# A change to a kernel

A Trainium2 kernel in raw Bass. Each change is traced through the code before it is run; then its result is given, and at the end why.

## The inputs

The reference program's inputs, by name, type and shape:

~~~text
L0_attn_T: float32 [1, 4096, 256]
L0_attn_norm_scale: float32 [256]
L0_attn_in_w: float32 [512, 256]
L0_attn_in_b: float32 [512]
L0_attn_dw_w: float32 [256, 1, 3]
L0_attn_dw_b: float32 [256]
L0_attn_pw_w: float32 [256, 256]
L0_attn_pw_b: float32 [256]
L0_attn_f_win: float32 [64, 256]
L0_attn_f_wout: float32 [256, 64]
L0_attn_f_logA: float32 [64]
L0_attn_f_B: float32 [64]
L0_attn_f_C: float32 [64]
L0_attn_f_logdt: float32 []
L0_attn_b_win: float32 [64, 256]
L0_attn_b_wout: float32 [256, 64]
L0_attn_b_logA: float32 [64]
L0_attn_b_B: float32 [64]
L0_attn_b_C: float32 [64]
L0_attn_b_logdt: float32 []
L0_attn_out_w: float32 [256, 256]
L0_attn_out_b: float32 [256]
L0_ffn_Wg: float32 [256, 8]
L0_ffn_W11: float32 [8, 256, 512]
L0_ffn_W12: float32 [8, 256, 512]
L0_ffn_W2: float32 [8, 512, 256]
~~~

## The kernel

This version passes the check below. Parts that the changes do not touch are left out, as marked.

~~~python
from contextlib import ExitStack
import concourse.bass as bass
from concourse import mybir
F32 = mybir.dt.float32
F32R = mybir.dt.float32r
I32 = mybir.dt.int32
U32 = mybir.dt.uint32
BF16 = mybir.dt.bfloat16
ALU = mybir.AluOpType
ACT = mybir.ActivationFunctionType
AX = mybir.AxisListType
P = 128
L, D = 4096, 256
E, I, TOPK = 8, 512, 2
N = 64
DC, IC = D // P, I // P
# ... lines 17 to 20 left out
ET = L * TOPK // P + E - 1
# ... lines 22 to 29 left out
def build(nc, x, xt, wg, w11, w12, w2, in_x, in_gate, pw, wint, woutt, out_wt, out_b, cols, out):
    ctx = ExitStack()
    with ctx:
        def sb(name, shape, dt=F32):
            return ctx.enter_context(nc.sbuf_tensor(name, shape, dt))
        def sem(name):
            return ctx.enter_context(nc.semaphore(name))
# ... lines 37 to 39 left out
        w11_lo_dram = nc.dram_tensor("w11_lo_rows", [P, E * DC * I], F32, kind="Internal").ap()
        w12_lo_dram = nc.dram_tensor("w12_lo_rows", [P, E * DC * I], F32, kind="Internal").ap()
        w2_lo_dram = nc.dram_tensor("w2_lo_rows", [P, E * IC * D], F32, kind="Internal").ap()
        w11_hi = sb("w11_hi", [P, E * DC, I], F32R)
        w12_hi = sb("w12_hi", [P, E * DC, I], F32R)
# ... lines 45 to 47 left out
        w2_hi = sb("w2_hi", [P, E * IC, D], F32R)
        wg_sb = sb("wg_sb", [P, DC, E + 1])
        in_sb = sb("in_sb", [P, 2, DC * D])
        inx_sb, ing_sb = (in_sb[:, k, :].rearrange("p (c n) -> p c n", c=DC) for k in range(2))
# ... lines 52 to 60 left out
        before = sb("before", [P, P], BF16)[:]
# ... lines 62 to 71 left out
        with nc.sbuf_tensor("seq", [P, DC, L + 8], F32) as seq, nc.sbuf_tensor("gate", [P, DC, L], F32) as gate:
            pass
        lo_place = sb("w11_lo", [P, E * DC * I + DC * 8], F32R)
        w11_lo = lo_place[:, 0:E * DC * I].rearrange("p (k i) -> p k i", i=I)
        w12_lo = sb("w12_lo", [P, E * DC, I], F32R)[:]
        w11_raw = seq[:].rearrange("p h l -> p (h l)")[:, 0:E * DC * I].rearrange("p (k i) -> p k i", i=I)
        w12_raw = gate[:].rearrange("p h l -> p (h l)").rearrange("p (k i) -> p k i", i=I)
# ... lines 79 to 85 left out
        ft_lo = [sb(f"ft_lo{b}", [P, IC, P], F32R)[:] for b in range(2)]
        sg = [sb(f"sg{b}", [P, I])[:] for b in range(2)]
        fu = [sb(f"fu{b}", [P, I])[:] for b in range(2)]
        ft_hi = [sb(f"ft_hi{b}", [P, IC, P], F32R)[:] for b in range(2)]
        yb = [sb(f"yb{b}", [P, D])[:] for b in range(2)]
        lo2_place = sb("w2_lo", [P, 2 * IC * D + 8], F32R)
        w2_lo = lo2_place[:, 0:2 * IC * D].rearrange("p (c d) -> p c d", d=D)
# ... lines 93 to 97 left out
        tile_ends = sb("tile_ends", [P, E], I32)
# ... lines 99 to 124 left out
        xt_raw = [a[:, DC * I:DC * I + L] for a in (w11_flat, w12_flat)]
        pw_sb = w12_flat[:, DC * I + L:DC * I + L + DC * D].rearrange("p (c d) -> p c d", d=D)
# ... lines 127 to 154 left out
        route_mem = [route_buffers(a) for a in (work[:, 0:1024], in_sb[:].rearrange("p a n -> p (a n)"))]
# ... lines 156 to 165 left out
            n = 1
            for k in shape:
                n *= k
            v = flat[:, at:at + n // 2].bitcast(BF16)
            if len(shape) == 3:
                v = v.rearrange("p (a b c) -> p a b c", b=shape[1], c=shape[2])
            if len(shape) == 4:
                v = v.rearrange("p (a b c d) -> p a b c d", b=shape[1], c=shape[2], d=shape[3])
            return v
        chosen_sum, chosen_of = part16(1800, NQB + 1, E), part(1824, E)
        x_var, x_neg = part(1024, NT), part(1056, NT)
        rank, rank_up, whole = part(1088, NQ), part(1152, NQ), part(1216, NQ)
        first_of_q, picked_rank = part(1280, NQ), part(1344, TOPK, QB // TOPK, E)
        place_x, tile_x, first_16 = part16(1472, NQ), part16(1504, NQ), part16(1536, E)
        picked_first = part16(1540, TOPK, NT, E)
        at_place = [half_of(a, k, QB // TOPK, P, TOPK) for a, k in ((w11_flat, 5120), (w11_flat, 6144), (w12_flat, 6144), (w12_flat, 7168))]
        pair_tile_x = [part16(at, 2, QB // TOPK, ET, TOPK) for at in (4096, 4096 + 8 * ET * 2)]
        at_tile = [half_of(w11_flat, at, QB // TOPK, ET, TOPK) for at in (1024, 1024 + QB * ET // 2)]
        zeros = states[:, 0, 0:D]
        w2_stage = [in_sb[:, h, :] for h in range(2)]
        bank = [ctx.enter_context(nc.psum_tensor(f"bank{k}", [P, 512], F32)) for k in range(8)]
        ps_t = bank[0:2]
        ps_p = bank[2:6]
        ps_l = bank[6]
        ps_u = bank[7]
        ps_x, ps_f = bank[0], bank[1]
        ps_r = [bank[k][:, 0:G * (E + 1)].rearrange("p (t e) -> p t e", e=E + 1) for k in (6, 2)]
        ps_c, ps_w, ps_n, ps_k = bank[7], bank[3], bank[5], [bank[k][:, 0:QB // TOPK * E].rearrange("p (t e) -> p t e", e=E) for k in (7, 4)]
# ... lines 194 to 202 stand in the diff
        pads_out = sem("pads_out")
        w11_in, w12_in = sem("w11_in"), sem("w12_in")
        x_all_in = [sem(f"x_all_in{k}") for k in range(NCH)]
        xt_in = [sem(f"xt_in{k}") for k in range(NCH)]
        colsum_done, wg_ready, var_ready, neg_ready, ranks_x, first_step, by_p_ready, sums_ready, counted, placed = (
            sem(n) for n in ("colsum_done", "wg_ready", "var_ready", "neg_ready", "ranks_x", "first_step", "by_p_ready", "sums_ready", "counted", "placed"))
        hi11_ready, hi12_ready, lo11_ready, lo12_ready, lo_out, lo_in, xt_step = (sem(n) for n in ("hi11_ready", "hi12_ready", "lo11_ready", "lo12_ready", "lo_out", "lo_in", "xt_step"))
        x1_out = sem("x1_out")
        x_in = [sem(f"x_in{b}") for b in range(2)]
        x_out = [sem(f"x_out{b}") for b in range(2)]
        xn_out = [sem(f"xn_out{b}") for b in range(2)]
        ln_step, mv_ready, rstd_step, rstd_ready, norm_ready = (sem(n) for n in ("ln_step", "mv_ready", "rstd_step", "rstd_ready", "norm_ready"))
        tr_done, xnt_ready, logits_done, logits_copied = (sem(n) for n in ("tr_done", "xnt_ready", "logits_done", "logits_copied"))
        neg_mean, t_step = sem("neg_mean"), sem("t_step")
        kept, t_ready, res_step, res_ready = (sem(n) for n in ("kept", "t_ready", "res_step", "res_ready"))
        proj_done, xz_ready, states_in = sem("proj_done"), sem("xz_ready"), sem("states_in")
        u_done, u_ready, fwd_done = (sem(n) for n in ("u_done", "u_ready", "fwd_done"))
        bwd_done, y_done, yg_ready, o_done, x2_ready = (sem(n) for n in ("bwd_done", "y_done", "yg_ready", "o_done", "x2_ready"))
        route_step, route_exp, ranks_done, chosen_ready, order_ready, below_max, oh_ready, inv_used, inv_done, slots_ready, tiles_ready = (
            sem(n) for n in ("route_step", "route_exp", "ranks_done", "chosen_ready", "order_ready", "below_max", "oh_ready", "inv_used", "inv_done", "slots_ready", "tiles_ready"))
        gates_ready, gates_out, x_rstd = sem("gates_ready"), sem("gates_out"), sem("x_rstd")
        gates_here = [sem(f"gates_here{p}") for p in range(XG)]
        xg_in = [sem(f"xg_in{p}") for p in range(XG)]
        xg_tr, xt_ready, g_done, v_done, sg_ready, f_step, f_ready = (sem(n) for n in ("xg_tr", "xt_ready", "g_done", "v_done", "sg_ready", "f_step", "f_ready"))
        f_tr, ft_hi_ready, ft_ready, ye_done, ye_ready, added = (sem(n) for n in ("f_tr", "ft_hi_ready", "ft_ready", "ye_done", "ye_ready", "added"))
        block = ctx.enter_context(nc.Block())
        def rows(dram, c):
            return dram[bass.ds(c * CH, CH), :].rearrange("(j p) d -> p j d", p=P)
        GATHERS = [(ET - p + XG - 1) // XG for p in range(XG)]
        MIN_TILES = L * TOPK // P // E
        def load_up(q, j, e):
# ... lines 234 to 243 stand in the diff
        def _(sp):
            def load_x(k):
                sp.dma_start(x_all[:, k * G:(k + 1) * G, :], rows(x, k)).then_inc(x_all_in[k], 16)
            sp.dma_start(wg_sb[:, :, 0:E], wg.rearrange("(c p) e -> p c e", p=P)).then_inc(s_wg, 16)
            for k in range(NCH):
                sp.dma_start(xt_raw[0][:, k * CH:(k + 1) * CH], xt[0:P, k * CH:(k + 1) * CH]).then_inc(xt_in[k], 16)
                load_x(k)
            sp.dma_start(pw_sb, pw.rearrange("(c p) d -> p c d", p=P)).then_inc(s_setw, 16)
            sp.dma_start(wint_sb, wint.rearrange("(c p) n -> p c n", p=P)).then_inc(s_setw, 16)
            sp.dma_start(woutt_sb, woutt).then_inc(s_setw, 16)
            sp.wait_ge(const_ready, 1)
            for dram in (xn_dram, x1_dram, out):
                sp.dma_start(dram[L:ROWS, :], zeros).then_inc(pads_out, 16)
# ... lines 257 to 289 stand in the diff
            sp.dma_start(outb_sb[:], out_b.to_broadcast([P, D])).then_inc(s_attw, 16)
            sp.wait_ge(added, 16 * ET)
            for b in range(2):
                sp.dma_start(xin[b], rows(x1_dram, b)).then_inc(x_in[b], 16)
            with sp.Fori(0, NCH // 2 - 1) as j:
                for b in range(2):
                    sp.wait_ge(norm_ready, j * 2 + (NCH + b + 1))
                    sp.dma_start(xin[b], rows(x1_dram, j * 2 + b + 2)).then_inc(x_in[b], 16)
            for b in range(2):
                sp.wait_ge(norm_ready, 2 * NCH - 1 + b)
                sp.dma_start(xin[b], rows(x1_dram, NCH - 1 - b)).then_inc(x_in[b], 16)
            sp.wait_ge(res_step, 1)
            sp.dma_start(xin[0], rows(x1_dram, NCH - 3)).then_inc(x_in[0], 16)
            def store_x2(i, b, c, ahead):
                sp.wait_ge(x2_ready, i + 1)
                sp.dma_start(rows(out, c), x2[b]).then_inc(x_out[b], 16)
                if ahead is not None:
                    sp.wait_ge(res_step, i + 2)
                    sp.dma_start(xin[1 - b], rows(x1_dram, ahead)).then_inc(x_in[1 - b], 16)
                sp.wait_ge(norm_ready, i + (2 * NCH + 1))
                sp.dma_start(rows(xn_dram, c), xn[b]).then_inc(xn_out[b], 16)
            with sp.Fori(0, NCH // 2 - 2) as j:
                for b in range(2):
                    store_x2(j * 2 + b, b, j * -2 + (NCH - 1 - b), j * -2 + (NCH - 4 - b))
            store_x2(NCH - 4, 0, 3, 0)
            for i in range(NCH - 3, NCH):
                store_x2(i, i % 2, NCH - 1 - i, None)
            for b in range(2):
                sp.wait_ge(xn_out[b], 16 * NCH)
                sp.wait_ge(x_out[b], 16 * (NCH // 2))
            sp.wait_ge(states_in, NCH)
            sp.dma_start(w11_lo.bitcast(F32).rearrange("p k i -> p (k i)"), w11_lo_dram).then_inc(lo_in, 16)
# ... lines 322 to 328 stand in the diff
                sp.wait_ge(xn_out[b], 16 * NCH)
            sp.wait_ge(added, 2 * 16 * ET)
        @block.gpsimd
        def _(pool):
            step = 0
            def link(ins):
                nonlocal step
                step += 1
                ins.then_inc(pool_const, 1)
                pool.wait_ge(pool_const, step)
            nc.gpsimd.memset(zeros, 0.0)
            nc.gpsimd.memset(neg_half[:], -0.5)
            nc.gpsimd.memset(ln_eps[:], LN_EPS)
            nc.gpsimd.memset(ssm[:, ONE:ONE + 1], 1.0)
            link(nc.gpsimd.memset(ident[:], 0.0))
            nc.gpsimd.affine_select(out=ident[:], in_=ident[:], compare_op=ALU.not_equal, fill=1.0, base=0,
                                    pattern=[[-1, P]], channel_multiplier=1)
            nc.gpsimd.memset(ones, 1.0)
            nc.gpsimd.memset(ones_f, 1.0)
            link(nc.gpsimd.memset(before, 1.0))
            nc.gpsimd.affine_select(out=before, in_=before, compare_op=ALU.is_gt, fill=0.0, base=0, pattern=[[1, P]], channel_multiplier=-1)
            nc.gpsimd.iota(place_row, pattern=[[-1, P], [0, TOPK]], base=0, channel_multiplier=0, allow_small_or_imprecise_dtypes=True)
            nc.gpsimd.iota(e_row[:], pattern=[[1, E]], base=0, channel_multiplier=0, allow_small_or_imprecise_dtypes=True)
            nc.gpsimd.iota(pad_id[:], pattern=[[1, 1]], base=L + 1, channel_multiplier=1, allow_small_or_imprecise_dtypes=True)
            nc.gpsimd.iota(p_plus_1[:], pattern=[[1, 1]], base=1, channel_multiplier=1, allow_small_or_imprecise_dtypes=True)
            nc.gpsimd.iota(tile_of_q[:], pattern=[[1, NT], [0, TOPK]], base=0, channel_multiplier=0,
                           allow_small_or_imprecise_dtypes=True).then_inc(const_ready, 1)
            def rsqrt_x(k, b):
                pool.wait_ge(var_ready, k + 1)
                here = slice(k * G, (k + 1) * G)
# ... lines 359 to 369 left out
            def rsqrt_rms(i, b):
                k = i + NCH
                pool.wait_ge(mv_ready, i + 1)
                nc.gpsimd.tensor_copy(x1_mean[:, bass.ds(i * G, G)], mv[:, b, :, 0])
# ... lines 374 to 378 left out
                nc.gpsimd.tensor_tensor(x1_rstd[:, bass.ds(i * G, G)], vars_[:, b, 0, :], neg_half[:], ALU.pow).then_inc(kept, 1)
# ... lines 380 to 387 left out
            def experts(r):
                base = r * ET
                def gather(t):
                    if t >= XG:
                        pool.wait_ge(xg_tr, t + (base + 1 - XG))
                    nc.gpsimd.indirect_dma_start(xg[t % XG], None, xn_dram,
                                                 bass.IndirectOffsetOnAxis(ap=idx_i[:, t:t + 1], axis=0)).then_inc(xg_in[t % XG], 16)
                def gather_gates(t):
                    nc.gpsimd.indirect_dma_start(gates_in[:, t % XG * E:(t % XG + 1) * E], None, gates_dram,
                                                 bass.IndirectOffsetOnAxis(ap=idx_g[:, t:t + 1], axis=0)).then_inc(gates_here[t % XG], 16)
                def scatter(t):
# ... lines 399 to 403 left out
                    nc.gpsimd.indirect_dma_start(x1_dram if r == 0 else out, bass.IndirectOffsetOnAxis(ap=idx_i[:, t:t + 1], axis=0), yb[t % 2], None,
# ... lines 405 to 433 left out
            pool.wait_ge(s_attw, 64)
            for b in range(2):
                residual(b, 0, b)
            with pool.Fori(0, NCH // 2 - 1) as j:
                for b in range(2):
                    rsqrt_ln(j * 2 + (b + 2 * NCH), b)
                    residual(j * 2 + (b + 2), j + 1, b)
            for b in range(2):
                rsqrt_ln(3 * NCH - 2 + b, b)
            experts(1)
        @block.scalar
        def _(act):
            act.dma_start(col[:], cols).then_inc(s_cols, 16)
            for k in range(NCH):
                act.dma_start(xt_raw[1][:, k * CH:(k + 1) * CH], xt[P:D, k * CH:(k + 1) * CH]).then_inc(xt_in[k], 16)
            act.wait_ge(s_cols, 16)
            nc.scalar.activation(ssm[:, EXPA:EXPA + 1], col[:, C_LOGA:C_LOGA + 1], ACT.Exp).then_inc(ssm_exp, 1)
            nc.scalar.activation(ssm[:, DT:DT + 1], col[:, C_LOGDT:C_LOGDT + 1], ACT.Exp).then_inc(ssm_exp, 1)
            act.wait_ge(ssm_step, 2)
            nc.scalar.activation(ssm[:, ABAR:ABAR + 1], ssm[:, ADT:ADT + 1], ACT.Exp).then_inc(ssm_exp, 1)
            def rows_t(k, b):
                act.wait_ge(tr_done, k + 1 - NCH)
                for h in range(DC):
                    last = nc.scalar.activation(xnt[b][:, h, :], ps_t[h][:], ACT.Copy)
                last.then_inc(xnt_ready, 1)
            def logits_out(n, c):
                act.wait_ge(logits_done, n + 1)
# ... lines 461 to 507 stand in the diff
                load_table(ACT.Sigmoid)
            def tiles_by_p():
                for g in range(NQB):
                    act.wait_ge(oh_ready, g + 1)
                    if g >= 2:
# ... lines 513 to 519 stand in the diff
                    act.wait_ge(f_tr, t + (base + 1))
                    if not (isinstance(t, int) and t < 2):
                        act.wait_ge(ye_done, t + base)
                    nc.scalar.activation(ft_hi[p].rearrange("p c k -> p (c k)"), ps_f[:], ACT.Copy).then_inc(ft_hi_ready, 1)
                def output(t, h, q):
                    act.wait_ge(ye_done, t + (base + 2))
                    act.wait_ge(gates_here[q], (h + (r * GATHERS[q] + 1)) * 16)
                    if not (isinstance(t, int) and t < 2):
                        act.wait_ge(added, t * 16 + 16 * (base - 1))
                    both = act.value_load(eid[0:1, bass.ds(t + 2, 1)], min_val=0, max_val=E * E - 1)
                    j = (both >> (E - 1).bit_length()).with_bounds(min_val=0, max_val=E - 1)
                    e = act.value_load(order[0:1, bass.ds(j, 1)].bitcast(I32), min_val=0, max_val=E - 1)
                    nc.scalar.activation(yb[q % 2], ps_u[:, 0:D], ACT.Copy, scale=gates_in[:, bass.ds(e + q * E, 1)]).then_inc(ye_ready, 1)
                def tile(t, h, q):
                    p = q % 2
                    early = t if isinstance(t, int) else ET
                    act.wait_ge(g_done, t + (base + 1))
                    if early > 1:
                        act.wait_ge(f_step, t + (base - 1))
                    nc.scalar.activation(sg[p], ps_g[p][:], ACT.Sigmoid).then_inc(sg_ready, 1)
                    if early > 0:
                        hidden_high(t - 1, 1 - p)
                    if early > 1:
                        output(t - 2, h + (q - 2) // XG, (q - 2) % XG)
                act.wait_ge(slots_ready, r + 1)
                act.wait_ge(tiles_ready, r + 1)
                unrolled = ET if r == 0 else XG
                for t in range(unrolled):
# ... lines 548 to 582 left out
            def rows_high(i, b):
# ... lines 584 to 586 left out
                for h in range(DC):
                    last = nc.scalar.activation(xt1_hi[b][:, h, 1:CH + 1], ps_t1[b][h][:], ACT.Copy)
                last.then_inc(xnt_ready, 1)
            def gate_out(i):
                for jc in range(DC):
                    act.wait_ge(proj_done, i * DC + (jc + 1))
                    nc.scalar.activation(gate[:, jc, bass.ds(i * CH, CH)], ps_p[2 + jc][:], ACT.Sigmoid,
# ... lines 594 to 602 left out
            def take_states(i, b, c):
                nc.scalar.activation(states[:, b, :], seq[:, 0, bass.ds(c * CH + 1, CH)], ACT.Copy).then_inc(states_in, 1)
            def norm_t(i, m, b, c):
# ... lines 606 to 608 left out
                for t in range(G):
                    last = nc.scalar.activation(t_rows[b][:, t, :], xin[b][:, t, :], ACT.Identity, bias=x1_mean[:, bass.ds(c * G + t, 1)])
                last.then_inc(t_step, 1)
                act.wait_ge(t_step, i + 1)
                for t in range(G):
                    last = nc.scalar.activation(t_rows[b][:, t, :], t_rows[b][:, t, :], ACT.Copy, scale=x1_rstd[:, bass.ds(c * G + t, 1)])
# ... lines 615 to 647 left out
        def _(dve):
# ... lines 649 to 683 left out
            def ln_apply(k, b, src, which=0):
                dve.wait_ge(rstd_ready, k + 1)
                for t in range(G):
                    last = nc.vector.tensor_scalar(xn[b][:, t, :], src(t), mv[:, b, t, 0:1], rstd[:, b, which, t:t + 1], ALU.subtract, ALU.mult)
                last.then_inc(norm_ready, 1)
            link, at = chain(route_step, 0)
            def top2_x(k):
                vals, top_e, onehot, chosen, _ = route_mem[0]
                here = slice(k * G, (k + 1) * G)
# ... lines 693 to 711 left out
            def places_x(g):
                onehot = route_mem[0][2]
                n = QB // TOPK
                here, q = slice(g * n, (g + 1) * n), slice(g * QB, (g + 1) * QB)
# ... lines 716 to 721 left out
                link(nc.vector.scalar_tensor_tensor(place_x[:, q], rank_up[:, q], -up_to_tile, rank[:, q], ALU.add, ALU.subtract))
                nc.vector.tensor_tensor(at_place[g], place_row.unsqueeze(1).to_broadcast([P, n, P, TOPK]),
                                        place_x[:, q].rearrange("p (t k) -> p t k", k=TOPK).unsqueeze(2).to_broadcast([P, n, P, TOPK]), ALU.is_equal)
            def top2(r, t0, t1):
                vals, top_e, onehot, chosen, _ = route_mem[r]
                lg = logits[:]
                here = slice(t0, t1)
# ... lines 729 to 739 left out
            def counts(cnt):
                shift, tiles, sorted_, first = (small[:, at_:at_ + E] for at_ in (0, 8, 17, 25))
# ... lines 742 to 744 left out
            def ends_of(sorted_):
                ends, past = (small[:, at_:at_ + E] for at_ in (41, 49))
                link(nc.vector.tensor_tensor_scan(ends, ssm[:, ONE:ONE + 1].to_broadcast([P, E]), sorted_, 0.0, ALU.mult, ALU.add))
                link(nc.vector.tensor_scalar(past, ends, -1.0 / P, None, ALU.mult))
                nc.vector.tensor_scalar(tile_ends[:], ends, 1.0 / P, None, ALU.mult)
                link(nc.vector.tensor_tensor(past_end, place_row[:, 0:ET, 0:1].to_broadcast([P, ET, E - 1]),
                                             past[:, 0:E - 1].unsqueeze(1).to_broadcast([P, ET, E - 1]), ALU.is_le))
            def indices(r):
# ... lines 753 to 764 left out
                nc.vector.scalar_tensor_tensor(idx_g[:], inv_t, float(-NT), pad, ALU.add, ALU.add).then_inc(tiles_ready, 1)
            def router_x():
# ... lines 767 to 782 left out
                known = slice(0, NQ - QB)
                link(nc.vector.scalar_tensor_tensor(tile_x[:, known], whole[:, known], -1.0 / P, first_of_q[:, known], ALU.mult, ALU.add))
                n = QB // TOPK
                for g in range(NQB):
                    q = slice(g * QB, (g + 1) * QB)
# ... lines 788 to 798 left out
                link(nc.vector.tensor_tensor(lg, lg, vals[:, :, 0:1].to_broadcast([P, NT, E]), ALU.subtract))
# ... lines 800 to 802 left out
            def router():
# ... lines 804 to 807 left out
                nc.vector.tensor_tensor(lg, lg, vals[:, :, 0:1].to_broadcast([P, NT, E]), ALU.subtract).then_inc(below_max, 1)
# ... lines 809 to 823 left out
                link(nc.vector.tensor_scalar(shifted, slot, 0.5 - P / 2, up_to_tile, ALU.add, ALU.add))
                nc.vector.tensor_scalar(tile_q, shifted, -up_to_tile, -1.0 / P, ALU.add, ALU.mult)
                link(nc.vector.scalar_tensor_tensor(place_q, shifted, -up_to_tile, slot, ALU.add, ALU.subtract))
                for g in range(NQB):
                    b = g % 2
                    q = slice(g * QB, (g + 1) * QB)
                    across = lambda a, n: a[:, q].rearrange("p (t k) -> p t k", k=TOPK).unsqueeze(2).to_broadcast([P, QB // TOPK, n, TOPK])
                    rows_ = lambda n: place_row[:, 0:n, :].unsqueeze(1).to_broadcast([P, QB // TOPK, n, TOPK])
                    if g == 1:
                        for k in range(2):
                            dve.wait_ge(xn_out[k], 16 * (NCH // 2) * (r + 1))
                    if g >= 2:
                        dve.wait_ge(inv_used, r * (NQB - 1) + g - 1)
                    here, of_tile = pair_tile[b][:, 0], pair_tile[b][:, 1]
                    link(nc.vector.tensor_tensor(here, rows_(ET), across(tile_q, ET), ALU.is_equal))
                    nc.vector.tensor_tensor(pair_place[b], rows_(P), across(place_q, P), ALU.is_equal)
                    link(nc.vector.tensor_tensor(of_tile, here, across(tile_of_q[:], ET), ALU.mult))
                    nc.vector.tensor_scalar(here, here, p_plus_1[:], None, ALU.mult).then_inc(oh_ready, 1)
                ends_of(sorted_)
                indices(1)
            def gates(r):
                vals, top_e, onehot, chosen, sums = route_mem[r]
                lg = logits[:]
                total, of_top, divisor, share = (sums[:, k * NT:(k + 1) * NT] for k in range(4))
                dve.wait_ge(route_exp, r + 1)
                link(nc.vector.reduce_sum(total, lg, AX.X))
                link(nc.vector.tensor_tensor(lg, lg, chosen, ALU.mult))
                link(nc.vector.reduce_sum(of_top, lg, AX.X))
# ... lines 852 to 880 stand in the diff
                    dve.wait_ge(xg_tr, t + (base + 1))
                    hi, lo = (a[p].rearrange("p c k -> p (c k)") for a in (xt_hi, xt_lo))
                    nc.vector.tensor_copy(hi, ps_x[:, 0:D]).then_inc(xt_step, 1)
                    dve.wait_ge(xt_step, t + (base + 1))
                    nc.vector.tensor_tensor(lo, ps_x[:, 0:D], hi.bitcast(F32), ALU.subtract).then_inc(xt_ready, 1)
                def hidden_low(t, p):
                    dve.wait_ge(ft_hi_ready, t + (base + 1))
                    hi, lo = (a[p].rearrange("p c k -> p (c k)") for a in (ft_hi, ft_lo))
                    nc.vector.tensor_tensor(lo, ps_f[:], hi.bitcast(F32), ALU.subtract).then_inc(ft_ready, 1)
                def tile(t, p, first=False, last=False):
                    dve.wait_ge(sg_ready, t + (base + 1))
                    nc.vector.tensor_tensor(sg[p], sg[p], ps_g[p][:], ALU.mult).then_inc(f_step, 1)
                    if not last:
                        rows_in(t + 1, 1 - p)
                    if not first:
                        hidden_low(t - 1, 1 - p)
                    dve.wait_ge(f_step, t + (base + 1))
# ... lines 898 to 912 stand in the diff
                        weights_step(t)
                else:
                    rows_in(0, 0)
                    gates(1)
                    tile(0, 0, first=True)
                    with dve.Fori(0, ET // 2 - 1) as h:
                        tile(h * 2 + 1, 1)
                        tile(h * 2 + 2, 0)
                    tile(ET - 2, 1)
                    tile(ET - 1, 0, last=True)
                hidden_low(ET - 1, 0)
            dve.wait_ge(s_wg, 16)
            dve.wait_ge(colsum_done, 1)
            nc.vector.memset(wg_sb[:, :, E:E + 1], 1.0 / D)
            nc.vector.memset(chosen_sum[:, 0, :], 0.0)
            nc.vector.scalar_tensor_tensor(wg_sb[:, :, 0:E], ps_c[:, 0:E].unsqueeze(1).to_broadcast([P, DC, E]), -1.0 / D, wg_sb[:, :, 0:E],
                                           ALU.mult, ALU.add).then_inc(wg_ready, 1)
            ssm_vectors()
            for k in range(NCH):
                top2_x(k)
                if k % 2 == 1:
                    sum_chosen(k // 2)
                if k in (3, 5, 7):
                    places_x((k - 3) // 2)
            router_x()
            experts(0)
            def stats_x1(i, m, b):
# ... lines 940 to 945 left out
            def rows_low(i, b, last=False):
                dve.wait_ge(xnt_ready, i + 1)
                for h in range(DC):
                    ins = nc.vector.tensor_tensor(xt1_lo[b][:, h, 1:CH + 1], ps_t1[b][h][:], xt1_hi[b][:, h, 1:CH + 1].bitcast(F32), ALU.subtract)
# ... lines 950 to 961 left out
            def take_u(c, b):
                dve.wait_ge(u_done, c + 1)
                nc.vector.tensor_scalar(seq[:, 0, bass.ds(c * CH + 1, CH)], ps_u1[b][:], v(UALL), v(BBAR), ALU.add, ALU.mult).then_inc(u_ready, 1)
            def scan_forward(c):
                here = seq[0:N, 0, bass.ds(c * CH + 1, CH)]
                dve.wait_ge(u_ready, c + 1)
                dve.wait_ge(fwd_done, c + 1)
                nc.vector.tensor_tensor_scan(here, ssm[0:N, ABAR:ABAR + 1].to_broadcast([N, CH]), here,
                                             seq[0:N, 0, bass.ds(c * CH, 1)], ALU.mult, ALU.add).then_inc(fwd_done, 1)
            dve.wait_ge(lo_out, 32 * E)
# ... lines 972 to 981 left out
            dve.wait_ge(ye_done, ET + 1)
# ... lines 983 to 989 left out
            for c in range(DC):
                nc.vector.scalar_tensor_tensor(m_lo[:, :, c, :], maps[c], ns[c], m_hi[:, :, c, :].bitcast(F32), ALU.mult, ALU.subtract)
                nc.vector.scalar_tensor_tensor(gate_lo[:, c, :], ing_sb[:, c, :], ns[c], gate_hi[:, c, :].bitcast(F32), ALU.mult, ALU.subtract)
# ... lines 993 to 1028 left out
            def gate_y(i, c):
                dve.wait_ge(y_done, i + 1)
                for h in range(DC):
                    last = nc.vector.tensor_tensor(mix[:, h, :], gate[:, h, bass.ds(c * CH, CH)], ps_p[h][:], ALU.mult)
# ... lines 1033 to 1075 left out
        def _(pe):
# ... lines 1077 to 1124 left out
            def ranks_of(k):
# ... lines 1126 to 1136 left out
                for t in range(k * G, (k + 1) * G):
                    i = t % n
                    mm = nc.tensor.matmul(ps_k[g % 2][:, i, :], before, chosen[:, t, :], start=False, stop=(i == n - 1))
                    if t == 0:
                        mm.then_inc(ye_done, 1)
# ... lines 1142 to 1161 left out
            def experts(r):
# ... lines 1163 to 1168 left out
                def up(p, w_hi_sb, w_lo_sb, dst, e, done):
                    for c in range(DC):
                        of = lambda w: w[:, bass.ds(e * DC + c, 1), :].rearrange("p a i -> p (a i)")
# ... lines 1172 to 1176 left out
                def hidden_in(t, p):
# ... lines 1178 to 1180 left out
                    for c in range(IC):
                        last = nc.tensor.transpose(ps_f[:, c * P:(c + 1) * P], fu[p][:, c * P:(c + 1) * P], ident[:])
                    last.then_inc(f_tr, 1)
                def down(t, p, e):
                    pe.wait_ge(w2_lo_in, e * 16 + (16 + E * 16 * r))
# ... lines 1186 to 1188 left out
                        pe.wait_ge(ye_ready, t + base)
                    for c in range(IC):
                        hi = w2_hi[:, bass.ds(e * IC + c, 1), :].rearrange("p a d -> p (a d)")
                        lo = w2_lo[:, bass.ds((e & 1) * IC + c, 1), :].rearrange("p a d -> p (a d)")
                        parts = ((ft_hi, hi), (ft_hi, lo), (ft_lo, hi))
                        for n, (f, w) in enumerate(parts):
                            last = nc.tensor.matmul(ps_u[:, 0:D], f[p][:, c, :], w, start=(c == 0 and n == 0),
                                                    stop=(c == IC - 1 and n == len(parts) - 1))
                    last.then_inc(ye_done, 1)
                def experts_of(t):
                    both = pe.value_load(eid[0:1, bass.ds(t, 1)], min_val=0, max_val=E * E - 1)
                    return both & (E - 1), (both >> (E - 1).bit_length()).with_bounds(min_val=0, max_val=E - 1)
                def tile(t, h, q):
                    p = q % 2
                    e, e_before = experts_of(t)
                    early = t if isinstance(t, int) else ET
                    pe.wait_ge(xt_ready, t + (base + 1))
                    if r == 0 and early == 1:
                        pe.wait_ge(wct_ready, 1)
                    up(p, w11_hi, w11_lo, ps_g, e, g_done)
                    if early != ET - 1:
                        rows_in(h + (q + 1) // XG, (q + 1) % XG)
                    if early > 0:
                        hidden_in(t - 1, 1 - p)
                    up(p, w12_hi, w12_lo, ps_v, e, v_done)
                    if early > 1:
                        down(t - 2, p, e_before)
                pe.wait_ge(slots_ready, r + 1)
# ... lines 1217 to 1224 stand in the diff
                rows_in(0, 0)
                weights(0)
                for t in range(turn):
                    tile(t, t // XG, t % XG)
                with pe.Fori(0, E - 1) as j:
                    weights(j + 1)
                    for q in range(turn):
                        tile(j * turn + (q + turn), j * 2 + (2 + q // XG), q % XG)
                for t in range(E * turn, ET):
                    tile(t, t // XG, t % XG)
                hidden_in(ET - 1, (ET - 1) % 2)
                for t in range(ET - 2, ET):
                    down(t, t % 2, experts_of(t + 2)[1])
            pe.wait_ge(const_ready, 1)
            center()
            pe.wait_ge(wg_ready, 1)
            for k in range(NCH):
                logits_x(k)
                if k > 0:
                    ranks_of(k - 1)
            count()
            ranks_of(NCH - 1)
            fold()
            router(0)
            experts(0)
            pe.wait_ge(s_attw, 64)
            pe.wait_ge(tap_ready, 1)
            for c in range(DC):
# ... lines 1253 to 1351 left out
def kernel(**inputs):
# ... lines 1353 to 1363 left out
    arrays = {
        "x": f["T"].reshape(L, D), "xt": f["T"].reshape(L, D).T, "wg": a["ffn_Wg"], "w11": a["ffn_W11"], "w12": a["ffn_W12"], "w2": a["ffn_W2"],
# ... lines 1366 to 1376 left out
~~~

## The check

Each version is built for the chip and then run in the instruction-level simulator with its race detector on. The run must end, and the outputs must be finite and agree with the reference within bounds. A version can fail by a data race, a semaphore race, a deadlock, NaN or inf, wrong values, a read of memory that it has not written, or a refusal by the build. The simulator fills memory that was never written with NaN and refuses most reads of bytes that still belong to an earlier tile. The race detector takes semaphore waits and drains, with what follows from them, as order. Queue order serves between TensorE's matmuls and transposes, except in the row-tile case below; on another engine it does not order a compute instruction's write after an earlier compute instruction's read, whatever the distance. It also counts as data races, when nothing orders them, two engines on one PSUM bank and 32-partition quadrant, reads included; two matmuls from different row tiles of one tiling mode into one bank and quadrant; and two Pool instructions in which different Q7 cores both read or both write the same 16 partitions, the cores being counted from each operand's start partition. A wait on an engine's compute instruction covers its earlier compute instructions. Most reads of SBUF or PSUM bytes last written under another tensor's name are refused, padding included.

## Change 1, to the kernel above

~~~diff
--- before.py
+++ after.py
@@ -194,9 +194,9 @@
         ps_t1, ps_u1 = [bank[0:2], [bank[3], bank[6]]], [bank[7], bank[2]]
         ps_g, ps_v = bank[2:4], bank[4:6]
         s_cols, s_setw, s_wg, s_attw = (sem(n) for n in ("s_cols", "s_setw", "s_wg", "s_attw"))
-        s_w2 = [sem(f"s_w2_{b}") for b in range(2)]
+        w2_in, staged = sem("w2_in"), sem("staged")
         hi2_ready, lo2_ready, w2_lo_in = sem("hi2_ready"), sem("lo2_ready"), sem("w2_lo_in")
-        w2_lo_out = [sem(f"w2_lo_out{b}") for b in range(2)]
+        w2_lo_out = sem("w2_lo_out")
         tap_ready, m_done, m_step, m_ready, lo_step, xlo_ready = (sem(n) for n in ("tap_ready", "m_done", "m_step", "m_ready", "lo_step", "xlo_ready"))
         pool_const, const_ready = sem("pool_const"), sem("const_ready")
         ssm_exp, ssm_step, wct_done, wct_ready = (sem(n) for n in ("ssm_exp", "ssm_step", "wct_done", "wct_ready"))
@@ -234,10 +234,12 @@
             k = slice(j * DC, (j + 1) * DC)
             q.dma_start(w11_raw[:, k, :], w11[bass.ds(e, 1)].rearrange("e (c p) i -> p (e c) i", p=P)).then_inc(w11_in, 16)
             q.dma_start(w12_raw[:, k, :], w12[bass.ds(e, 1)].rearrange("e (c p) i -> p (e c) i", p=P)).then_inc(w12_in, 16)
-        def load_down(q, e):
-            for h in range(2):
-                q.dma_start(w2_stage[h].rearrange("p (c d) -> p c d", d=D),
-                            w2[bass.ds(e, 1)].rearrange("e (c p) d -> p (e c) d", p=P)[:, 2 * h:2 * h + 2, :]).then_inc(s_w2[h], 16)
+        def load_down(q, j, e):
+            q.dma_start(w2_hi[:, j * IC:(j + 1) * IC, :].bitcast(F32), w2[bass.ds(e, 1)].rearrange("e (c p) d -> p (e c) d", p=P)).then_inc(w2_in, 16)
+        def load_slot(q, j):
+            e = expert_of_slot(q, j)
+            load_up(q, j, e)
+            load_down(q, j, e)
         def expert_of_slot(q, j):
             return q.value_load(order[0:1, j:j + 1].bitcast(I32), min_val=0, max_val=E - 1)
         @block.sync
@@ -257,33 +259,41 @@
             for k in range(NCH):
                 if k == NCH - 2:
                     sp.wait_ge(order_ready, 1)
-                    e = expert_of_slot(sp, 0)
-                    load_up(sp, 0, e)
-                    load_down(sp, e)
+                    load_slot(sp, 0)
                 sp.wait_ge(norm_ready, k + 1)
                 sp.dma_start(rows(xn_dram, k), xn[k % 2]).then_inc(xn_out[k % 2], 16)
             sp.dma_start(x1_dram[0:L, :].rearrange("(p t) d -> p (t d)", p=P), x.rearrange("(p t) d -> p (t d)", p=P)).then_inc(x1_out, 16)
             def store_gates(r):
                 sp.wait_ge(gates_ready, r + 1)
                 sp.dma_start(gates_dram.rearrange("(p t) e -> p (t e)", p=P), logits[:].rearrange("p t e -> p (t e)")).then_inc(gates_out, 16)
-            def load_w2_lo(r):
-                for j in range(E):
-                    b = j % 2
-                    if j == 0:
-                        sp.wait_ge(tiles_ready, r + 1)
-                    if r == 0:
-                        for h in range(2):
-                            sp.wait_ge(w2_lo_out[h], 16 * (j + 1))
-                    if j >= 2:
-                        used = sp.value_load(tile_ends[0:1, j - 2:j - 1], min_val=0, max_val=ET) + (r * ET + 1)
-                        sp.wait_ge(ye_done, used)
-                    if 16 * j + E * 16 * r > 0:
-                        sp.wait_ge(w2_lo_in, 16 * j + E * 16 * r)
-                    sp.dma_start(w2_lo[:, b * IC:(b + 1) * IC, :].bitcast(F32).rearrange("p c d -> p (c d)"),
-                                 w2_lo_dram[:, j * IC * D:(j + 1) * IC * D]).then_inc(w2_lo_in, 16)
-                sp.wait_ge(w2_lo_in, E * 16 * (r + 1))
+            def load_w2_lo(r, j):
+                b = j % 2
+                if j == 0:
+                    sp.wait_ge(tiles_ready, r + 1)
+                if r == 0:
+                    sp.wait_ge(w2_lo_out, 16 * (j + 1))
+                if j >= 2:
+                    used = sp.value_load(tile_ends[0:1, j - 2:j - 1], min_val=0, max_val=ET) + (r * ET + 1)
+                    sp.wait_ge(ye_done, used)
+                if 16 * j + E * 16 * r > 0:
+                    sp.wait_ge(w2_lo_in, 16 * j + E * 16 * r)
+                sp.dma_start(w2_lo[:, b * IC:(b + 1) * IC, :].bitcast(F32).rearrange("p c d -> p (c d)"),
+                             w2_lo_dram[:, j * IC * D:(j + 1) * IC * D]).then_inc(w2_lo_in, 16)
+            def store_up_lo(j):
+                k = slice(j * DC, (j + 1) * DC)
+                for ready, lo, dram in ((lo11_ready, w11_lo, w11_lo_dram), (lo12_ready, w12_lo, w12_lo_dram)):
+                    sp.wait_ge(ready, DC * (j + 1))
+                    sp.dma_start(dram[:, j * DC * I:(j + 1) * DC * I], lo[:, k, :].bitcast(F32).rearrange("p k i -> p (k i)")).then_inc(lo_out, 16)
             store_gates(0)
-            load_w2_lo(0)
+            load_w2_lo(0, 0)
+            for j in range(1, E):
+                sp.wait_ge(ye_done, j + 1)
+                load_slot(sp, j)
+            store_up_lo(0)
+            for j in range(1, E):
+                load_w2_lo(0, j)
+                store_up_lo(j)
+            sp.wait_ge(w2_lo_in, E * 16)
             sp.dma_start(inx_sb, in_x.rearrange("(c p) n -> p c n", p=P)).then_inc(s_attw, 16)
             sp.dma_start(ing_sb, in_gate.rearrange("(c p) n -> p c n", p=P)).then_inc(s_attw, 16)
             sp.dma_start(outw_sb[:], out_wt.rearrange("(c p) n -> p c n", p=P)).then_inc(s_attw, 16)
@@ -322,7 +332,9 @@
             sp.wait_ge(yg_ready, NCH)
             sp.dma_start(w12_lo.bitcast(F32).rearrange("p k i -> p (k i)"), w12_lo_dram).then_inc(lo_in, 16)
             store_gates(1)
-            load_w2_lo(1)
+            for j in range(E):
+                load_w2_lo(1, j)
+            sp.wait_ge(w2_lo_in, E * 16 * 2)
             sp.wait_ge(pads_out, 48)
             for b in range(2):
                 sp.wait_ge(x_out[b], 16 * (NCH // 2))
@@ -461,47 +473,36 @@
                 nc.scalar.activation(logits[:, bass.ds(c * G, G), :].rearrange("p t e -> p (t e)"), ps_l[:, 0:G * E], ACT.Copy).then_inc(logits_copied, 1)
             def load_table(function):
                 nc.scalar.activation(table[:], ssm[:, ONE:ONE + 1], function)
-            def high_up(j):
-                k = slice(j * DC, (j + 1) * DC)
+            def high_up(j, c):
                 act.wait_ge(w11_in, 16 * (j + 1))
-                nc.scalar.activation(w11_hi[:, k, :], w11_raw[:, k, :], ACT.Copy).then_inc(hi11_ready, 1)
-            def high_value(j):
-                k = slice(j * DC, (j + 1) * DC)
+                nc.scalar.activation(w11_hi[:, j * DC + c, :], w11_raw[:, j * DC + c, :], ACT.Copy).then_inc(hi11_ready, 1)
+            def high_value(j, c):
                 act.wait_ge(w12_in, 16 * (j + 1))
-                nc.scalar.activation(w12_hi[:, k, :], w12_raw[:, k, :], ACT.Copy).then_inc(hi12_ready, 1)
-            def high_down(j):
-                for h in range(2):
-                    k = slice(j * IC + 2 * h, j * IC + 2 * h + 2)
-                    act.wait_ge(s_w2[h], 16 * (j + 1))
-                    nc.scalar.activation(w2_hi[:, k, :].rearrange("p c d -> p (c d)"), w2_stage[h], ACT.Copy).then_inc(hi2_ready, 1)
+                nc.scalar.activation(w12_hi[:, j * DC + c, :], w12_raw[:, j * DC + c, :], ACT.Copy).then_inc(hi12_ready, 1)
+            def high_down(j, h):
+                at_ = w2_hi[:, j * IC + 2 * h:j * IC + 2 * h + 2, :].rearrange("p c d -> p (c d)")
+                act.wait_ge(w2_in, 16 * (j + 1))
+                if j > 0:
+                    act.wait_ge(w2_lo_out, 16 * j)
+                nc.scalar.activation(w2_stage[h], at_.bitcast(F32), ACT.Copy).then_inc(staged, 1)
+                act.wait_ge(staged, 2 * j + h + 1)
+                nc.scalar.activation(at_, w2_stage[h], ACT.Copy).then_inc(hi2_ready, 1)
             def store_low(j):
-                for h in range(2):
-                    act.wait_ge(lo2_ready, 2 * j + h + 1)
-                    at_ = (j * IC + 2 * h) * D
-                    act.dma_start(w2_lo_dram[:, at_:at_ + 2 * D], w2_stage[h]).then_inc(w2_lo_out[h], 16)
-                k = slice(j * DC, (j + 1) * DC)
-                for ready, lo, dram in ((lo11_ready, w11_lo, w11_lo_dram), (lo12_ready, w12_lo, w12_lo_dram)):
-                    act.wait_ge(ready, j + 1)
-                    act.dma_start(dram[:, j * DC * I:(j + 1) * DC * I], lo[:, k, :].bitcast(F32).rearrange("p k i -> p (k i)")).then_inc(lo_out, 16)
+                act.wait_ge(lo2_ready, 2 * j + 2)
+                act.dma_start(w2_lo_dram[:, j * IC * D:(j + 1) * IC * D], in_sb[:].rearrange("p h n -> p (h n)")).then_inc(w2_lo_out, 16)
             def weights_step(t):
                 j, s = t // MIN_TILES + 1, t % MIN_TILES
                 if t == 0:
                     store_low(0)
                 if j < E:
-                    if s == 0:
-                        load_up(act, j, expert_of_slot(act, j))
-                    if s == 1:
-                        for h in range(2):
-                            act.wait_ge(w2_lo_out[h], 16 * j)
-                        load_down(act, expert_of_slot(act, j))
-                    if s == 3:
-                        high_up(j)
-                    if s == 4:
-                        high_value(j)
-                    if s == 5:
-                        high_down(j)
-                    if s == 7:
-                        store_low(j)
+                    if s in (1, 2):
+                        high_up(j, s - 1)
+                    if s in (3, 4):
+                        high_value(j, s - 3)
+                    if s in (5, 6):
+                        high_down(j, s - 5)
+                if s == 0 and 2 <= j <= E:
+                    store_low(j - 1)
             def router_exp(r):
                 act.wait_ge(below_max, r + 1)
                 nc.scalar.activation(logits[:].rearrange("p t e -> p (t e)"), logits[:].rearrange("p t e -> p (t e)"), ACT.Exp).then_inc(route_exp, 1)
@@ -513,7 +514,8 @@
                         act.wait_ge(inv_used, g - 1)
                     nc.scalar.activation(pair_tile_x[g % 2][:, 0], at_tile[g % 2], ACT.Copy, scale=p_plus_1[:]).then_inc(by_p_ready, 1)
                     if g > 0:
-                        (high_up, high_value, high_down)[g - 1](0)
+                        for c in range(2):
+                            (high_up, high_value, high_down)[g - 1](0, c)
             def experts(r):
                 base = r * ET
                 def hidden_high(t, p):
@@ -852,29 +854,25 @@
                 link(nc.vector.scalar_tensor_tensor(divisor, total, SUM_EPS, of_top, ALU.mult, ALU.add))
                 link(nc.vector.reciprocal(share, divisor))
                 nc.vector.scalar_tensor_tensor(lg, lg, 0.5, share.unsqueeze(2).to_broadcast([P, NT, E]), ALU.mult, ALU.mult).then_inc(gates_ready, 1)
-            def low_up(j):
-                k = slice(j * DC, (j + 1) * DC)
-                dve.wait_ge(hi11_ready, j + 1)
-                nc.vector.tensor_tensor(w11_lo[:, k, :], w11_raw[:, k, :], w11_hi[:, k, :].bitcast(F32), ALU.subtract).then_inc(lo11_ready, 1)
-            def low_value(j):
-                k = slice(j * DC, (j + 1) * DC)
-                dve.wait_ge(hi12_ready, j + 1)
-                nc.vector.tensor_tensor(w12_lo[:, k, :], w12_raw[:, k, :], w12_hi[:, k, :].bitcast(F32), ALU.subtract).then_inc(lo12_ready, 1)
-            def low_down(j):
-                for h in range(2):
-                    k = slice(j * IC + 2 * h, j * IC + 2 * h + 2)
-                    dve.wait_ge(hi2_ready, 2 * j + h + 1)
-                    nc.vector.tensor_tensor(w2_stage[h], w2_stage[h], w2_hi[:, k, :].bitcast(F32).rearrange("p c d -> p (c d)"),
-                                            ALU.subtract).then_inc(lo2_ready, 1)
+            def low_up(j, c):
+                dve.wait_ge(hi11_ready, DC * j + c + 1)
+                nc.vector.tensor_tensor(w11_lo[:, j * DC + c, :], w11_raw[:, j * DC + c, :], w11_hi[:, j * DC + c, :].bitcast(F32), ALU.subtract).then_inc(lo11_ready, 1)
+            def low_value(j, c):
+                dve.wait_ge(hi12_ready, DC * j + c + 1)
+                nc.vector.tensor_tensor(w12_lo[:, j * DC + c, :], w12_raw[:, j * DC + c, :], w12_hi[:, j * DC + c, :].bitcast(F32), ALU.subtract).then_inc(lo12_ready, 1)
+            def low_down(j, h):
+                dve.wait_ge(hi2_ready, 2 * j + h + 1)
+                nc.vector.tensor_tensor(w2_stage[h], w2_stage[h], w2_hi[:, j * IC + 2 * h:j * IC + 2 * h + 2, :].bitcast(F32).rearrange("p c d -> p (c d)"),
+                                        ALU.subtract).then_inc(lo2_ready, 1)
             def weights_step(t):
                 j, s = t // MIN_TILES + 1, t % MIN_TILES
                 if j < E:
-                    if s == 4:
-                        low_up(j)
-                    if s == 5:
-                        low_value(j)
-                    if s == 6:
-                        low_down(j)
+                    if s in (2, 3):
+                        low_up(j, s - 2)
+                    if s in (4, 5):
+                        low_value(j, s - 4)
+                    if s in (6, 7):
+                        low_down(j, s - 6)
             def experts(r):
                 base = r * ET
                 def rows_in(t, p):
@@ -898,15 +896,18 @@
                     dve.wait_ge(v_done, t + (base + 1))
                     nc.vector.tensor_tensor(fu[p], sg[p], ps_v[p][:], ALU.mult).then_inc(f_ready, 1)
                 if r == 0:
-                    low_up(0)
-                    low_value(0)
+                    for c in range(DC):
+                        low_up(0, c)
+                    for c in range(DC):
+                        low_value(0, c)
                     dve.wait_ge(pads_out, 48)
                     rows_in(0, 0)
                     nc.vector.tensor_scalar(woc_sb[:], woutt_sb, col[:, C_C:C_C + 1], None, ALU.mult)
                     dve.wait_ge(wct_done, 1)
                     nc.vector.tensor_copy(wct_sb[:].rearrange("p c n -> p (c n)"), ps_w[:, 0:D])
                     nc.vector.tensor_copy(v(UB), ps_w[:, D:D + 1]).then_inc(wct_ready, 1)
-                    low_down(0)
+                    for h in range(2):
+                        low_down(0, h)
                     gates(0)
                     for t in range(ET):
                         tile(t, t % 2, first=(t == 0), last=(t == ET - 1))
@@ -1217,8 +1218,8 @@
                 pe.wait_ge(tiles_ready, r + 1)
                 def weights(j):
                     if r == 0:
-                        pe.wait_ge(lo11_ready, j + 1)
-                        pe.wait_ge(lo12_ready, j + 1)
+                        pe.wait_ge(lo11_ready, DC * (j + 1))
+                        pe.wait_ge(lo12_ready, DC * (j + 1))
                 if r == 1:
                     pe.wait_ge(lo_in, 32)
                 turn = 2 * XG
~~~

### Trace

1. The diff, hunk by hunk.
- Semaphores: `s_w2[2]` becomes `w2_in` and `staged`; the list `w2_lo_out[2]` becomes one semaphore.
- `load_down` now writes `w2_hi` slot j directly with a DMA. New `load_slot` does three loads: w11, w12, w2.
- SP, slot 0: `load_slot(sp, 0)` at `k == NCH - 2`.
- SP, round 0: `load_w2_lo` takes j. A new loop issues `load_slot(sp, 1..7)` behind `ye_done`. `store_up_lo` moves from ACT to SP.
- SP, round 1: the loop over j, then the final `w2_lo_in` wait.
- ACT: `high_*` run in halves; `high_down` goes through `w2_stage`; `store_low` is one DMA; loads leave `weights_step`.
- ACT `tiles_by_p`: two halves per call.
- DVE: `low_*` in halves, with a new step table and new slot 0 loops.
- PE: `weights` thresholds become `DC * (j + 1)`.

2. Constants. MIN_TILES = 4096·2/128/8 = 8, ET = 64+7 = 71, DC = 2, IC = 4. One slot of w11 or w12 is 1024 fp32 per partition, and so is one slot of w2.

3. Counts of the halved steps. ACT increments `hi11_ready` once per (j, c), and DVE waits for `DC * j + c + 1`: slot 0 gives 1, 2; slot 1 gives 3, 4; slot 7 gives 15, 16. PE waits for `DC * (j + 1)`: 2, 4, 16. `hi2_ready` and `staged` count 2j+h+1. `tiles_by_p` does c = 0, 1 for g = 1, 2, 3. All agree. `lo_out` gets 32 per slot, 256 in all, which is DVE's `32 * E`.

4. Coverage of the step table. ACT t = 1..6 handles slot 1, and t = 49..54 handles slot 7. `store_low(j - 1)` at s = 0 for 2 <= j <= 8 falls at t = 8 (slot 1), ..., t = 56 (slot 7). `store_low(0)` falls at t = 0. Each slot is stored once.

5. `high_down`: do the two ACT copies race? The first reads `at_.bitcast(F32)` and writes `w2_stage[h]`; `act.wait_ge(staged, 2 * j + h + 1)` precedes the copy back into `at_`. Before the stage is overwritten, `act.wait_ge(w2_lo_out, 16 * j)` shows that the previous store has read it, and that store had waited for `lo2_ready` 2j. Closed. Both copies are SBUF to SBUF on ScalarE, and the write back into `w2_hi` is F32R, so the matmul operand has a rounding writer.

6. In-place lows: `lo_place` has 8192+16 = 8208 columns, the size of `seq` (2·4104), allocated after `seq` and `gate` close, so `w11_lo` appears to share the bytes of `w11_raw`. DVE reads raw and writes lo at the same elements after `hi11_ready`. Distinct halves are disjoint. Closed.

7. Does the new SP loop deadlock? `ye_done` gets 1 from `ranks_of`, then one for each `down`. Slot 1 needs `ye_done` 2, which is down(0) in PE tile(2). ACT step 1 waits for `w11_in` 32. PE tile(2) needs `xt_ready` 3 from DVE tile(1), which needs sigmoid 1 from ACT tile(1). On DVE the step follows the tile; ACT's call site is left out. With the step after the tile, ACT tile(1) is already done when it blocks, so down(0) goes ahead. `down(0)` needs `w2_lo_in` 16, issued by `load_w2_lo(0, 0)` ahead of the loop. Slot 7 needs `ye_done` 8, down(6) in PE tile(8), behind `weights(1)`: `lo11_ready` 4 and `lo12_ready` 4, which rest on slot 1 alone. No cycle is visible.

8. Do the slot loads overwrite something live? `xt_raw`, `at_tile`, `at_place` and `pw_sb` are views of `w11_flat` and `w12_flat` from column 1024 on; the definitions of those flats are left out. The uses visible are in routing and in the `wct` product; PE waits for `wct_ready` at tile 1, before down(0), and DVE reads `woutt_sb` before that increment. Slots 1..7 follow `ye_done` 2, so these uses are ordered. What else lies in `w2_hi` is left out.

9. What orders the increments of the load semaphores? `load_slot(sp, j)` adds 16 to each of `w11_in`, `w12_in` and `w2_in` for every j, with only this wait between slots: `sp.wait_ge(ye_done, j + 1)`. The consumers wait on prefixes: `act.wait_ge(w11_in, 16 * (j + 1))`, `act.wait_ge(w12_in, 16 * (j + 1))`, `act.wait_ge(w2_in, 16 * (j + 1))`. Before the change each load of slot j came from ACT itself, after ACT had waited for slot j-1's count. Is there a substitute order now?

10. w11, slot 2. It is issued at `ye_done` 3, down(1) in PE tile(3). That tile needs `xt_ready` 4, from DVE tile(2) after `sg_ready` 3, from ACT tile(2). With ACT's step after its tile, step 1 has already waited for `w11_in` 32. So w11 slot 1 has landed before slot 2 is issued.

11. w12, slot 2, is issued beside it. ACT first waits for `w12_in` 32 in `high_value(1, 0)` at t = 3. Reaching down(1) needs ACT only through tile(2), so nothing has observed `w12_in` 32 when slot 2's w12 DMA starts. With slot 0 complete the count is 16, and slots 1 and 2 can be in flight together. The threshold 32 can then be met by, say, 12 increments of slot 1 and 4 of slot 2. The Trainium skill's DMA page warns of exactly this: two DMAs in flight on one semaphore let a wait pass before the earlier one has fully landed, and completion is not FIFO per issuing engine. SP's queue order does not close it.

12. A middle trip makes it wider. ACT first waits for `w11_in` 48 at t = 9. Slot 3 is issued at `ye_done` 4, and slots 4..7 at 5..8, all through PE tile(8). None of these issues waits for a load's count of 48 or more. So up to six w11 loads share one semaphore while ACT waits for 48. `w2_in` is the same: ACT first waits for 32 at t = 5, whereas slots 2 and 3 go out at `ye_done` 3 and 4, before any observation of 32.

13. Other shared DMA semaphores. `load_w2_lo` still waits for `16 * j + E * 16 * r` before each issue, so `w2_lo_in` has one in flight. `w2_lo_out` is serialized by the wait in `high_down`. `lo_out` has several stores in flight, but the printed wait is for the full 256. These close; only the three load semaphores do not.

14. Reuse of `in_sb`: `sp.wait_ge(w2_lo_in, E * 16)` precedes `inx_sb`. The load of slot 7's low part waited for `w2_lo_out` 128, so the stage has been read. Closed.

15. Weighing. Halved counts, staging and the SP order hold on the printed lines. The fault is the removed serialization of `w12_in`, `w2_in` and `w11_in`. It is met first at ACT's `w12_in` 32 in step 3, beside slot 2's load, and is structural in the wait relations rather than dependent on values. The same lack of order would let ACT read raw weights before they land, but the direct form is a prefix wait that a different DMA's increments can meet. The forecast is a semaphore race.

Verdict before the run: it fails with a semaphore race (chance of passing: 9 in 100).

### Result

The version failed with a semaphore race.

~~~text
SemaphoreRace: Activation (I-2735) waits for semaphore $124 w12_in >= 32, which can be met by SP (I-130) (incremented it to 32) and also by SP (I-147) (incremented it to 48): on hardware the wait may pass after either.
~~~

## Trying a fix

Step 11 found it: Activation's `w12_in >= 32` is met by SP's I-130 (slot 1, to 32) or I-147 (slot 2, to 48). `w11_in` and `w2_in` share the slip. SP must wait for `16 * j` on each before issuing slot j, as `load_w2_lo` does.

~~~diff
--- before.py
+++ after.py
@@ -289,4 +289,6 @@
             for j in range(1, E):
                 sp.wait_ge(ye_done, j + 1)
+                for landed in (w11_in, w12_in, w2_in):
+                    sp.wait_ge(landed, 16 * j)
                 load_slot(sp, j)
             store_up_lo(0)
~~~

Slots 0 to j-1 give each semaphore exactly 16·j before slot j is issued, so every later increment follows those that Activation's wait for that count needs. The new waits rest only on DMAs already issued, so they add no cycle, and no semaphore or space is added. What remains is a fault that the first message hid, perhaps in the left-out users of `w2_hi` or the flats. That risk is the smaller one. Chance of passing: 80 in 100.

The patched version passed the check.

The run confirms that SP's waits for `16 * j` clear the race report and block nothing; it was not made on a chip. The patch cures the fault for all three semaphores, though no run tested one alone. At j = 1 the waits add no order, since `load_w2_lo(0, 0)` already brings it. Given up is the overlap of one slot's loads with the next slot's; SP's later stores and loads also queue behind these waits.

## Why change 1 failed

A wait for a count on a shared semaphore is sound when each increment that it did not count is ordered after the wait, or after the increments that it counted. The Trainium skill's DMA page gives the reason: each DMA's engines finish independently, so two DMAs in flight can fill one count together. Before the change ACT gave that order itself: it issued slots 1 to 7 after `high_up`, `high_value` and `high_down` had waited for the previous slot. On a chip ACT could copy raw weights that have not landed; that harm was not run here.

The trace in hindsight. Steps 9, 11 and 12 decided it and hold. In step 9, "only this wait" holds from slot 1 on: before slot 1 SP also waits in `store_gates(0)` and `load_w2_lo(0, 0)`. Steps 7 and 10 rested on the left-out ACT call site of `weights_step`. The weakness that step 12 named for `w11_in` and `w2_in` is not in the message; the patched version orders both as well. Its pass also settles, for that version in the simulator, step 7's deadlock doubt and step 8's doubt about overwritten views, since it keeps the SP loop's `ye_done` waits and destinations.

To carry over. When the issue of DMAs is moved or its waits change, check each wait for a part of a shared semaphore's total: every increment that it does not count must be ordered after the wait, or after the increments that it counts. Observing the previous count before the next issue gives that order, and a semaphore of its own for each DMA in flight makes it unnecessary. A wait for the full total, as DVE's wait for `32 * E` on `lo_out`, leaves no uncounted increment and lets several DMAs be in flight.
